# A change to a kernel

A Trainium2 kernel in raw Bass. Each change is traced through the code before it is run; then its result is given, and at the end why.

## The inputs

The reference program's inputs, by name, type and shape:

~~~text
x: float32 [12500, 256]
src: int32 [200000]
dst: int32 [200000]
edge_attr_96: float32 [200000, 96]
L0_gnn_u: float32 [8, 64]
L0_gnn_W1: float32 [608, 1024]
L0_gnn_b1: float32 [1024]
L0_gnn_W2: float32 [1024, 256]
L0_gnn_b2: float32 [256]
L1_gnn_W1: float32 [256, 256]
L1_gnn_att_src1: float32 [4, 64]
L1_gnn_att_dst1: float32 [4, 64]
L1_gnn_b1: float32 [256]
L1_gnn_W2: float32 [256, 256]
L1_gnn_att_src2: float32 [1, 256]
L1_gnn_att_dst2: float32 [1, 256]
L1_gnn_b2: float32 [256]
~~~

## The kernel

This version passes the check below. Parts that the changes do not touch are left out, as marked.

~~~python
import numpy as np
from contextlib import ExitStack, contextmanager
import concourse.bass as bass
from concourse import mybir
F32 = mybir.dt.float32
BF16 = mybir.dt.bfloat16
I32 = mybir.dt.int32
ALU = mybir.AluOpType
ACT = mybir.ActivationFunctionType
AX = mybir.AxisListType
P = 128
XF = 256
EF = 96
BIG = 1e30
LN_EPS = 1e-5
PAD_NODE = 1 << 20
GROUP = 28
TAPER = (14, 7, 7)
SLOTS = 4
class Shapes:
    def __init__(self, nodes, edges):
        self.N, self.E = nodes, edges
        self.NT = -(-nodes // (14 * P)) * 14
        self.NP = self.NT * P
        self.ET = -(-edges // (32 * P)) * 32
        self.EP = self.ET * P
        self.EA = -(-edges // P)
        self.EAP = self.EA * P
        body = self.EA - sum(TAPER)
        sizes = [body % GROUP] * (body % GROUP > 0) + [GROUP] * (body // GROUP) + list(TAPER)
        self.groups = []
        for n, size in enumerate(sizes):
            self.groups.append(Group(n, sum(sizes[:n]), size, sizes))
class Group:
    def __init__(self, n, first, size, sizes):
        self.n, self.first, self.size, self.end = n, first, size, first + size
        self.slot, self.use = n % SLOTS, n // SLOTS
        self.landed = 16 * sum(sizes[n % SLOTS:n + 1:SLOTS])
@contextmanager
def stage(nc, tag):
    used = []
    def sem(name):
        used.append(nc.alloc_semaphore(f"{tag}_{name}"))
        return used[-1]
    with ExitStack() as c:
        yield c, sem
    nc.clear_and_free_semaphores(used)
    nc.all_engine_barrier()
class Chain:
    def __init__(self, eng, sem):
        self.eng, self.sem, self.n = eng, sem, 0
    def __call__(self, ins):
        ins.then_inc(self.sem, 1)
        self.n += 1
        self.eng.wait_ge(self.sem, self.n)
def attention(nc, s, layer, H, keep, dr, io):
    EA = s.EA
    W = XF + 2 * H
    V = XF + H
    D = XF // H
    HP = H * P
# ... lines 62 to 68 stand in the diff
        pb = lambda n: c.enter_context(nc.psum_tensor(f"{n}{layer}", [P, 512], F32))
        rows = sb("rows_", [P, SLOTS, GROUP, W])
        ad = sb("ad_", [P, EA, H])
        own = sb("own_", [P, W])
        z = sb("z_", [P, GROUP, H])
        zm = sb("zm_", [P, GROUP, H])
        fw = sb("fw_", [P, H, GROUP])
        fa = sb("fa_", [P, H])
        fade = sb("fade_", [P, H])
        before = sb("before_", [P, V])
        diag = sb("diag_", [P, H, P])
        flows = sb("flows_", [P, H, P])
        flowsT = sb("flowsT_", [P, H, P])
        top = sb("top_", [P, H])
        new = sb("new_", [P, H])
# ... lines 84 to 89 stand in the diff
        lower = flows[:, 0, :]
        gath_in = [sem(f"gath_in{i}") for i in range(SLOTS)]
        stored = [sem(f"stored{i}") for i in range(SLOTS)]
# ... lines 93 to 103 stand in the diff
            if layer == 1:
                sp.dma_start(nat, runs(io["dst"][0:s.EAP])).then_inc(nat_in, 16)
                sp.dma_start(nat_prev, runs(io["dst_prev"][0:s.EAP])).then_inc(nat_in, 16)
            sp.wait_ge(keep["first_out"], 16 * s.NT * layer)
# ... lines 108 to 114 stand in the diff
        def _(p):
            p.indirect_dma_start(out=own[:, :], out_offset=None, in_=table,
                                 in_offset=bass.IndirectOffsetOnAxis(ap=keep["dst0"][:, 0:1], axis=0)).then_inc(own_in, 16)
            for g in groups:
                if layer == 1 and g.n == SLOTS - 1:
# ... lines 120 to 126 stand in the diff
                        out=rows[:, g.slot, k, :], out_offset=None, in_=table,
                        in_offset=bass.IndirectOffsetOnAxis(ap=keep["src"][:, e:e + 1], axis=0),
                    ).then_inc(gath_in[g.slot], 16)
            for i in range(SLOTS):
                p.wait_ge(stored[i], 16 * len(groups[i::SLOTS]))
            p.indirect_dma_start(out=fix[:, :], out_offset=None, in_=rows_out,
                                 in_offset=bass.IndirectOffsetOnAxis(ap=keep["head"][:, 0:1], axis=0)).then_inc(fix_in, 16)
            p.wait_ge(fixed, 1)
            p.indirect_dma_start(out=rows_out, out_offset=bass.IndirectOffsetOnAxis(ap=keep["head"][:, 0:1], axis=0),
                                 in_=fix[:, :], in_offset=None).then_inc(keep["sums_out"], 16)
        @block.tensor
        def _(pe):
            if layer == 1:
                pe.wait_ge(ends_ready, 1)
                pe.matmul(pB[:, 0:P], keep["ones"][:, :], diag[:, 0, :], start=True, stop=True).then_inc(ends_spread, 1)
            pe.wait_ge(tops_ready, 1)
            pe.matmul(pB[:, 0:HP], keep["ones"][:, :], diag[:, :, :].rearrange("p h q -> p (h q)"),
                      start=True, stop=True).then_inc(tops_spread, 1)
            pe.wait_ge(flows_ready, 2)
            for h in range(H):
# ... lines 147 to 153 stand in the diff
                          skip_group_check=True)
                mm = pe.matmul(pO[:, XF + h:XF + h + 1], flowsT[:, h, :], ends[:, XF + h:XF + h + 1], start=True, stop=True,
                               skip_group_check=True)
            mm.then_inc(carried, 1)
        @block.scalar
        def _(a):
            for g in groups:
                here = rows[:, g.slot, 0:g.size, :]
                a.wait_ge(zm_ready, g.n + 1)
                a.activation(here[:, :, XF:V], zm[:, 0:g.size, :], ACT.Exp).then_inc(w_ready, 1)
                if g.n:
# ... lines 165 to 175 stand in the diff
            a.wait_ge(flows_turned, 1)
            a.activation(flowsT[:, :, :].rearrange("p h q -> p (h q)"), pT[:, 0:HP], ACT.Copy).then_inc(flows_copied, 1)
        @block.vector
        def _(v):
            link = Chain(v, vec)
            def prepare():
                chain = Chain(v, ready)
                same, off = keep["same"], keep["off"]
                v.wait_ge(nat_in, 32)
                chain(v.tensor_tensor(same[:, :], nat, nat_prev, ALU.is_equal))
                chain(v.tensor_copy(small[:, 0:1], nat[:, EA - 1:EA]))
                chain(v.tensor_scalar(diag[:, 0, :], keep["ident"][:, :], small[:, 0:1], None, ALU.mult))
                v.sem_inc(ends_ready, 1)
                chain(v.tensor_tensor_scan(lead[:, 1:EA], same[:, 1:EA], same[:, 1:EA], 1.0, ALU.mult, ALU.min))
                chain(v.tensor_reduce(small[:, 1:2], lead[:, 1:EA], AX.X, ALU.add))
                chain(v.scalar_tensor_tensor(out=keep["head"][:, :], in0=keep["pidx"][:, :], scalar=float(EA), in1=small[:, 1:2],
                                             op0=ALU.mult, op1=ALU.add))
                chain(v.memset(same[:, 0:1], 0.0))
                chain(v.tensor_scalar(off[:, 0:EA], same[:, :], -1.0, BIG, ALU.add, ALU.mult))
                chain(v.memset(off[:, EA:EA + 1], -BIG))
                chain(v.tensor_scalar(lower, keep["iota"][:, :], keep["pidx"][:, :], None, ALU.is_lt))
                chain(v.tensor_copy(small[:, 2:3], nat[:, 0:1]))
                v.wait_ge(ends_spread, 1)
                chain(v.scalar_tensor_tensor(out=keep["flow"][:, :], in0=pB[:, 0:P], scalar=small[:, 2:3], in1=lower,
                                             op0=ALU.is_equal, op1=ALU.mult))
                chain(v.tensor_scalar(keep["flow"][:, :], keep["flow"][:, :], -1.0, BIG, ALU.add, ALU.mult))
                v.sem_inc(prepared, 1)
            def destination_scores():
                v.wait_ge(first_in, 16)
                v.wait_ge(own_in, 16)
                link(v.tensor_copy(ad[:, 0, :], own[:, V:W]))
                for h in range(H):
                    link(v.tensor_tensor_scan(ad[:, :, h], keep["same"][:, :], ad[:, :, h], 0.0, ALU.mult, ALU.add))
            def maxima(g):
                here, n = rows[:, g.slot, 0:g.size, :], g.size
                prev = rows[:, groups[g.n - 1].slot, groups[g.n - 1].size - 1, :]
                v.wait_ge(gath_in[g.slot], g.landed)
                link(v.tensor_tensor(z[:, 0:n, :], here[:, :, XF:V], ad[:, g.first:g.end, :], ALU.add))
                link(v.scalar_tensor_tensor(out=z[:, 0:n, :], in0=z[:, 0:n, :], scalar=0.2, in1=z[:, 0:n, :],
                                            op0=ALU.mult, op1=ALU.max))
                for h in range(H):
                    start = prev[:, V + h:V + h + 1] if g.n else -BIG
                    link(v.tensor_tensor_scan(fw[:, h, 0:n], keep["off"][:, g.first:g.end], z[:, 0:n, h], start, ALU.add, ALU.max))
                for h in range(H):
                    link(v.tensor_tensor_scan(here[:, ::-1, V + h], keep["off"][:, g.first + 1:g.end + 1][:, ::-1],
                                              fw[:, h, 0:n][:, ::-1], -BIG, ALU.add, ALU.max))
                v.tensor_tensor(zm[:, 0:n, :], z[:, 0:n, :], here[:, :, V:W], ALU.subtract).then_inc(zm_ready, 1)
                if g.n:
                    v.scalar_tensor_tensor(out=fa[:, :], in0=prev[:, V:W], scalar=keep["off"][:, g.first:g.first + 1],
                                           in1=here[:, 0, V:W], op0=ALU.add, op1=ALU.subtract).then_inc(fa_ready, 1)
            def weigh(g):
                here = rows[:, g.slot, 0:g.size, :]
                v.wait_ge(w_ready, g.n + 1)
                for k in range(0, by_vector[g.n], 4):
# ... lines 230 to 246 stand in the diff
                    e = g.first + k
                    if k < n:
# ... lines 249 to 263 stand in the diff
            destination_scores()
            for g in groups:
                maxima(g)
                if g is last:
                    done = Chain(v, vec_t)
                    v.tensor_tensor(diag[:, :, :], keep["ident"][:, :].unsqueeze(1).to_broadcast([P, H, P]),
                                    rows[:, g.slot, g.size - 1, V:W].unsqueeze(2).to_broadcast([P, H, P]), ALU.mult).then_inc(tops_ready, 1)
                weigh(g)
                chain_rows(g)
            v.wait_ge(tops_spread, 1)
            done(v.tensor_tensor(flows[:, :, :], pB[:, 0:HP].rearrange("p (h q) -> p h q", h=H),
                                 keep["flow"][:, :].unsqueeze(1).to_broadcast([P, H, P]), ALU.add))
            done(v.tensor_reduce(top[:, :], flows[:, :, :], AX.X, ALU.max))
            v.wait_ge(fix_in, 16)
            done(v.tensor_tensor(new[:, :], fix[:, V:W], top[:, :], ALU.max))
            v.tensor_tensor(flows[:, :, :], flows[:, :, :], new[:, :].unsqueeze(2).to_broadcast([P, H, P]),
                            ALU.subtract).then_inc(exponents, 1)
            v.tensor_tensor(old[:, :], fix[:, V:W], new[:, :], ALU.subtract).then_inc(exponents, 1)
            v.wait_ge(exponents, 2)
            done(v.tensor_copy(fix[:, V:W], new[:, :]))
            v.wait_ge(flows_ready, 2)
            done(v.tensor_tensor(fix[:, 0:XF].rearrange("p (h d) -> p h d", h=H), fix[:, 0:XF].rearrange("p (h d) -> p h d", h=H),
                                 old[:, :].unsqueeze(2).to_broadcast([P, H, D]), ALU.mult))
            done(v.tensor_tensor(fix[:, XF:V], fix[:, XF:V], old[:, :], ALU.mult))
            v.wait_ge(carried, 1)
            v.tensor_tensor(fix[:, 0:V], fix[:, 0:V], pO[:, 0:V], ALU.add).then_inc(fixed, 1)
            v.wait_ge(fixed, 1)
class At:
    def __init__(self, turn, k, per=2):
        self.turn, self.k, self.per = turn, k, per
        self.n = turn * per + k
        self.par = k % 2
        self.slot = k % per
        self.half = turn + k // per
    def plus(self, d):
        return At(self.turn, self.k + d, self.per)
def steps(eng, first, loop_first, loop_end, end, step, per=2):
    for n in range(first, loop_first):
        step(At(0, n, per), n)
    turns = max(0, (loop_end - loop_first) // per)
    if turns:
        with eng.Fori(0, turns) as turn:
            for k in range(per):
                step(At(turn, loop_first + k, per), None)
    for n in range(loop_first + per * turns, end):
        step(At(0, n, per), n)
def edge_chains(nc, s, io, dr, keep):
    NT, NP, ET = s.NT, s.NP, s.ET
    JB = 14
    NBL = NT // JB
    COUNTS = 3
    EW = s.EP // P
    G = next(g for g in range(16, 0, -1) if EW % g == 0)
    GB = G // 2
    BW = EW // 2
    BLOCKS = s.EP // 2
    NS = s.NT // 2
    HID = io["w1"].shape[1]
    HC = HID // P
    GF = io["u"].shape[1]
    N2 = 2 * P
    XB = 3
    NG = EW // G
    BUFS = 3
    with stage(nc, "edge_chains") as (c, sem):
        sb = lambda n, sh, dt=F32: c.enter_context(nc.sbuf_tensor(n, sh, dt))
        last_all = sb("last_all", [P, ET])
        ea = sb("ea", [P, BUFS, G, EF])
        duo = sb("duo", [P, 2, 2, GB, EF])
        run = sb("run", [P, BUFS, GB, 2, EF])
        begin = sb("begin_e", [P, 2, EF])
        last_run = sb("last_run", [P, 2, EF])
        nat = sb("nat", [P, EW], I32)
        nat_prev = sb("nat_prev", [P, EW], I32)
        same = sb("same_e", [P, EW])
        joins = sb("joins", [P, BW])
        parts_off = sb("parts_off", [P, BW])
        cut = sb("cut_e", [P, 2])
        count_i = sb("count_i", [P, EW], I32)
        place = last_all[:, 0:EW]
# ... lines 344 to 358 left out
        carry = sb("carry_e", [P, 2, EF])
        fix = keep["als"][:, :, :].rearrange("p j h -> p (j h)")[:, 0:2 * EF].rearrange("p (m f) -> p m f", m=2)
        pU = [c.enter_context(nc.psum_tensor(f"pU{i}", [P, 512], F32)) for i in range(3)]
        pE = pU[0][0:EF, :].rearrange("p (m e) -> p m e", m=4)
        pC = pU[1][:, 0:2 * EF].rearrange("p (m f) -> p m f", m=2)
        pB = pU[2][:, 0:HC]
# ... lines 365 to 375 left out
        end = sb("end", [P, NT])
# ... lines 377 to 384 left out
        rows = sb("dst_rows", [P, 2, JB, P], I32)
# ... lines 386 to 401 left out
        pT = c.enter_context(nc.psum_tensor("pT_pre", [P, 2, N2], F32))
        pH = [c.enter_context(nc.psum_tensor(f"pH{i}", [P, 512], F32)) for i in range(4)]
# ... lines 404 to 412 left out
        nat_in, counted, masked, chained = sem("nat_in"), sem("counted"), sem("masked"), sem("chained")
# ... lines 414 to 423 left out
        block = c.enter_context(nc.Block())
        LAST = (NG - 1) % BUFS
        eav = io["ea"].rearrange("(p e) f -> p e f", p=P)
        runv = dr["rows"][0:BLOCKS, :].rearrange("(p b) f -> p b f", p=P)
# ... lines 428 to 441 left out
        def _(sp):
# ... lines 443 to 457 left out
            for q in range(2):
                sp.dma_start(dr["rows"][BLOCKS + q * P:BLOCKS + (q + 1) * P, :],
                             begin[:, :, :].rearrange("p m f -> p (m f)")).then_inc(blank_out, 16)
            for g in range(NG):
                if g == NG - 1:
                    sp.wait_ge(chained, 2 * GB * g + GB)
                    sp.dma_start(runv[:, g * GB:g * GB + GB // 2, :], run[:, g % BUFS, 0:GB // 2, :, :]
                                 .rearrange("p b m f -> p b (m f)")).then_inc(stored[g % BUFS], 16)
                    sp.wait_ge(chained, 2 * GB * (g + 1))
                    sp.dma_start(runv[:, g * GB + GB // 2:(g + 1) * GB, :], run[:, g % BUFS, GB // 2:GB, :, :]
                                 .rearrange("p b m f -> p b (m f)")).then_inc(stored[g % BUFS], 16)
                    continue
# ... lines 470 to 472 left out
                sp.wait_ge(chained, 2 * GB * (g + 1))
# ... lines 474 to 486 left out
        def _(a):
            def statistics(n):
# ... lines 489 to 492 left out
                for t in range(2):
                    a.activation(junk[:, t, :], x[:, q, t, :], ACT.Copy, accum_out=total[:, q, t:t + 1]).then_inc(totals, 1)
                a.wait_ge(totals, 4 * n + 2)
                a.activation(mean[:, q, :], total[:, q, :], ACT.Copy, scale=-1.0 / XF).then_inc(means, 1)
# ... lines 497 to 510 left out
            def turned_rows(n):
# ... lines 512 to 514 left out
                a.activation(hT[:, n % 2, :, :], pT[:, :, :], ACT.Copy).then_inc(t_copied, 1)
# ... lines 516 to 533 left out
            for i, (c0, w) in enumerate(SPREADS):
                a.wait_ge(spread, i + 1)
                a.activation(last_all[:, c0:c0 + w], pU[i % 2][:, 0:w], ACT.Copy).then_inc(spread_copied, 1)
# ... lines 537 to 558 left out
        def _(g):
# ... lines 560 to 571 left out
            for b in range(NBL):
# ... lines 573 to 575 left out
                for q in range(JB):
                    g.indirect_dma_start(
                        out=rows[:, b % 2, q, :], out_offset=None, in_=tiles_of("dst"),
# ... lines 579 to 585 left out
            g.indirect_dma_start(out=fix[:, :, :].rearrange("p m f -> p (m f)"), out_offset=None, in_=dr["rows"],
                                 in_offset=bass.IndirectOffsetOnAxis(ap=head_i[:, 0:1], axis=0)).then_inc(fix_in, 16)
            g.wait_ge(fixed, 2)
            g.indirect_dma_start(out=dr["rows"], out_offset=bass.IndirectOffsetOnAxis(ap=head_i[:, 0:1], axis=0),
                                 in_=fix[:, :, :].rearrange("p m f -> p (m f)"), in_offset=None).then_inc(keep["fix_out"], 16)
        @block.tensor
        def _(pe):
            pe.wait_ge(w_in, 16 * 4)
            for k in range(HC):
                mm = pe.matmul(pB[:, k:k + 1], w1u[:, k * P:(k + 1) * P], u0[:, :], start=True, stop=True,
# ... lines 596 to 603 left out
            def counts(n):
                if n == TURN_AT:
                    pe.wait_ge(end_ready, 1)
                    pe.transpose(pU[0][0:NT, 0:P], end[:, :], keep["ident"][:, :]).then_inc(end_turned, 1)
# ... lines 608 to 613 left out
            def turn(n):
# ... lines 615 to 617 left out
                for t in range(2):
                    for i in range(2):
                        mm = pe.transpose(pT[:, i, t * P:(t + 1) * P], hrow[:, n % 2, t, i * P:(i + 1) * P], keep["ident"][:, :])
# ... lines 621 to 646 left out
            for m in range(2):
                mm = pe.transpose(pC[:, m, :], carryT[:, m, 0:P], keep["ident"][0:EF, 0:EF])
            mm.then_inc(back, 1)
        @block.vector
        def _(v):
# ... lines 652 to 660 left out
            v.tensor_tensor(same[:, :], nat[:, :], nat_prev[:, :], ALU.is_equal).then_inc(masked, 1)
            v.memset(joins[:, 0:1], 0.0).then_inc(masked, 1)
            v.wait_ge(masked, 5)
            v.tensor_tensor(joins[:, 1:BW], same[:, 1:EW - 1:2], same[:, 2:EW:2], ALU.mult).then_inc(masked, 1)
            v.tensor_scalar(cut[:, 0:1], same[:, 0:1], -1.0, BIG, ALU.add, ALU.mult).then_inc(masked, 1)
            v.tensor_scalar(cut[:, 1:2], same[:, EW - 1:EW], -1.0, BIG, ALU.add, ALU.mult).then_inc(masked, 1)
# ... lines 667 to 682 left out
            def edges_of_tile(b):
                js = slice(b * JB, (b + 1) * JB)
                v.wait_ge(rows_in[b % 2], 16 * JB * (b // 2 + 1))
                v.tensor_tensor(le[:, :, :], rows[:, b % 2, :, :], node[:, js].unsqueeze(2).to_broadcast([P, JB, P]),
# ... lines 687 to 690 left out
            def ends():
                done(v.scalar_tensor_tensor(out=end[:, :], in0=full_i[:, :], scalar=float(P), in1=part[:, :],
                                            op0=ALU.mult, op1=ALU.add))
                v.sem_inc(end_ready, 1)
                done(v.tensor_scalar(endm[:, :], end[:, :], -1.0, 0.0, ALU.add, ALU.max))
# ... lines 696 to 709 left out
            def blocks_of_nodes():
                cnt = keep["cnt"]
                done(v.tensor_tensor(first_f[:, :], end[:, :], cnt[:, :], ALU.subtract))
                done(v.tensor_copy(keep["gather"][:, 1, :], first_f[:, :]))
                done(v.tensor_copy(half_i[:, 1, :], end[:, :]))
# ... lines 715 to 725 left out
                done(v.tensor_tensor(keep["first"][:, :], at_row[:, :], beyond[:, :], ALU.add))
# ... lines 727 to 729 left out
                done(v.scalar_tensor_tensor(out=lone[:, 1, :], in0=half[:, 1, :], scalar=-2.0, in1=end[:, :],
# ... lines 731 to 734 left out
            def heads_of_runs():
                link = Chain(v, headed)
                v.wait_ge(counted, 3)
                link(v.scalar_tensor_tensor(out=place[:, 1:EW], in0=same[:, 1:EW], scalar=float(EW), in1=count_i[:, 1:EW],
# ... lines 739 to 751 left out
                link(v.tensor_tensor(whole[:, 0:1], whole[:, 0:1], same[:, 0:1], ALU.mult))
# ... lines 753 to 773 left out
            def pairs_of_edges(g):
                v.wait_ge(ea_in[g % BUFS], 16 * (g // BUFS + 1))
                if g >= 2:
                    v.wait_ge(chained, 2 * GB * (g - 1))
                for m, op in enumerate((ALU.add, ALU.max)):
                    v.tensor_tensor(duo[:, g % 2, m, :, :], ea[:, g % BUFS, 0:G:2, :], ea[:, g % BUFS, 1:G:2, :],
                                    op).then_inc(paired, 1)
            pairs_of_edges(0)
            for e in range(BW):
# ... lines 783 to 785 left out
                if k == 0 and g == 1:
                    v.wait_ge(bias_ready, 1)
                    v.tensor_tensor(b1[:, :], b1[:, :], pB[:, :], ALU.add).then_inc(bias_added, 1)
# ... lines 789 to 796 left out
                for m, (by, op0, op1) in enumerate(((joins, ALU.mult, ALU.add), (parts_off, ALU.add, ALU.max))):
                    before = begin[:, m, :] if e == 0 else run[:, (e - 1) // GB % BUFS, (e - 1) % GB, m, :]
                    if e:
                        v.wait_ge(chained, 2 * e + m - 1)
                    v.scalar_tensor_tensor(out=run[:, g % BUFS, k, m, :], in0=before, scalar=by[:, e:e + 1],
                                           in1=duo[:, g % 2, m, k, :], op0=op0, op1=op1).then_inc(chained, 1)
# ... lines 803 to 806 left out
            v.wait_ge(chained, 2 * BW)
            v.tensor_scalar(last_run[:, 0, :], run[:, LAST, GB - 1, 0, :], same[:, EW - 1:EW], None,
# ... lines 809 to 821 left out
            v.tensor_copy(carry[:, :, :], pC[:, :, :]).then_inc(masked, 1)
            v.wait_ge(masked, 13)
            v.wait_ge(fix_in, 16)
            v.scalar_tensor_tensor(out=fix[:, 0, :], in0=carry[:, 0, :], scalar=same[:, 0:1], in1=fix[:, 0, :],
                                   op0=ALU.mult, op1=ALU.add).then_inc(fixed, 1)
            v.scalar_tensor_tensor(out=fix[:, 1, :], in0=carry[:, 1, :], scalar=cut[:, 0:1], in1=fix[:, 1, :],
# ... lines 828 to 835 left out
def node_mlp(nc, s, io, dr, keep):
    NT, NS = s.NT, s.NT // 2
    HID = io["w1"].shape[1]
    HC = HID // P
    H = 4
# ... lines 841 to 843 left out
    R = 3 * EF - 2 * P
    EA = s.EA
    BACK = 6
    with stage(nc, "node_mlp") as (c, sem):
        sb = lambda n, sh, dt=F32: c.enter_context(nc.sbuf_tensor(n, sh, dt))
        pb = lambda n: c.enter_context(nc.psum_tensor(n, [P, 512], F32))
# ... lines 850 to 883 left out
        zeros = sb("zeros", [P, EA])
        dst0 = sb("dst0", [P, 1], I32)
        pF0, pM2, pG, pGo = pb("pF0"), pb("pM2"), pb("pG_"), pb("pGo")
        pF1 = pG
        pM1 = [pb(f"pM1{i}") for i in range(4)]
# ... lines 889 to 911 left out
        block = c.enter_context(nc.Block())
# ... lines 913 to 918 left out
        def all_steps(eng, step, first=-1):
            steps(eng, first, LOOP, LOOP_END, NS + 1, step)
        @block.sync
        def _(sp):
# ... lines 923 to 926 left out
            def step(at, n):
# ... lines 928 to 936 left out
                prev = at.plus(-1)
                if n is None or n >= 1:
                    sp.wait_ge(x1b_ready, prev.n + 1)
                    sp.dma_start(tile2(x1v, prev.n), x1b[:, prev.par, :, :]).then_inc(x1_out[prev.par], 16)
                    sp.wait_ge(go_copied, prev.n * 2 + 3)
                    sp.dma_start(tile2(gv, prev.n), grow[:, prev.par, :, :]).then_inc(g_out[prev.par], 16)
# ... lines 943 to 951 left out
            for h in range(H):
                sp.dma_start(first1[:, h * EA:(h + 1) * EA], zeros[:, :]).then_inc(zeros_out, 16)
# ... lines 954 to 963 left out
        def _(g):
# ... lines 965 to 971 left out
            def last_pairs(n):
                for t in range(2):
                    g.indirect_dma_start(
                        out=agg[:, n % 2, t, :], out_offset=None, in_=dr["rows"],
                        in_offset=bass.IndirectOffsetOnAxis(ap=keep["gather"][:, 0, 2 * n + t:2 * n + t + 1], axis=0),
                    ).then_inc(agg_in[n % 2], 16)
            def scores_to_edges(n):
                for j in range(2 * n, 2 * n + 2):
                    g.wait_ge(ald_ready, j + 1)
                    g.indirect_dma_start(
                        out=dr["first1"], out_offset=bass.IndirectOffsetOnAxis(ap=keep["first"][:, j:j + 1], axis=0),
# ... lines 983 to 999 left out
        def _(pe):
# ... lines 1001 to 1008 left out
            def step(at, n):
                nxt, prev = at.plus(1), at.plus(-1)
                mlp = n is None or 0 <= n < NS
                if mlp:
                    pe.wait_ge(t_copied, at.n + 2)
                    pe.wait_ge(m1_added, at.n * KK + 2)
                    for h in range(2):
                        for kk in range(KK):
                            rows = slice(kk * R, (kk + 1) * R)
                            pe.matmul(pM1[kk][:, h * N2:(h + 1) * N2], w1r[rows, h, :], fT[rows, at.par, 2, :],
# ... lines 1019 to 1021 left out
                if n is None or n >= 1:
                    pe.wait_ge(h1_ready, prev.n * 2 + 2)
# ... lines 1024 to 1039 left out
                if n is None or n >= 1:
                    pe.wait_ge(gt_copied, prev.n + 2)
# ... lines 1042 to 1045 left out
                for t in range(2):
                    if n == 1 and t == 0:
                        pe.wait_ge(projected, 1)
                    if n is None or n >= 1:
                        pe.wait_ge(go_copied, prev.n * 2 + (t + 1))
# ... lines 1051 to 1066 left out
        def _(a):
# ... lines 1068 to 1079 left out
            def step(at, n):
                nxt, prev = at.plus(1), at.plus(-1)
                mlp = n is None or 0 <= n < NS
                if n is None or n >= 1:
                    roots(prev, 1)
# ... lines 1085 to 1088 left out
                if n is None or n >= 1:
                    normal(prev, 1, x1[:, prev.par, :, :], h1[:, :, :], h1_ready)
# ... lines 1091 to 1109 left out
        def _(v):
# ... lines 1111 to 1187 left out
            def step(at, n):
                nxt, prev = at.plus(1), at.plus(-1)
# ... lines 1190 to 1192 left out
                if back:
                    result(prev, None if n is None else n - 1)
# ... lines 1195 to 1199 left out
                if back:
                    inverse(prev, 1)
# ... lines 1202 to 1210 left out
                if back:
                    v.wait_ge(gt_ready, prev.n + 1)
# ... lines 1213 to 1220 left out
                if back:
                    for t in range(2):
                        v.wait_ge(go_ready, prev.n * 2 + (t + 1))
                        if t == 0 and (n is None or n >= 3):
                            v.wait_ge(g_out[prev.par], prev.half * 16)
                        v.tensor_copy(keep["ald"][:, bass.ds(prev.n * 2 + t, 1), :].rearrange("p o h -> p (o h)"),
                                      pGo[:, XF + H:WG]).then_inc(ald_ready, 1)
                        v.tensor_copy(keep["als"][:, bass.ds(prev.n * 2 + t, 1), :].rearrange("p o h -> p (o h)"),
                                      pGo[:, XF:XF + H])
                        if n is not None and t == 0 and prev.n == 0:
                            v.wait_ge(g1b_in, 16)
                            v.wait_ge(g1b_filled, 1)
                        v.tensor_tensor(grow[:, prev.par, t, :], pGo[:, 0:WG], g1b[:, :], ALU.add).then_inc(go_copied, 1)
                        if t == 0 and (n is None or n + 2 < NS):
                            joined_edges(at.plus(2), None if n is None else n + 2)
                if back:
                    biased(prev, None if n is None else n - 1)
# ... lines 1238 to 1259 left out
class Shares:
    def __init__(self, nc, c, sem, s, layer, H, keep, dr):
        self.s, self.H, self.keep = s, H, keep
        self.W = XF + 2 * H
        self.CH = 2 * PER
        self.rows = dr[f"sums{layer}"]
        sb = lambda n, sh: c.enter_context(nc.sbuf_tensor(f"{n}_c{layer}", sh, F32))
# ... lines 1267 to 1271 left out
        self.layer = layer
    def gather(self, g, n):
        for u in range(2):
            j = 2 * n + u
            g.indirect_dma_start(
                out=self.acc[:, n // PER % 2, j % self.CH, :], out_offset=None, in_=self.rows,
# ... lines 1278 to 1280 left out
        s, H, keep = self.s, self.H, self.keep
# ... lines 1282 to 1286 left out
        H, js = self.H, slice(ch * self.CH, (ch + 1) * self.CH)
# ... lines 1288 to 1299 left out
        H, js = self.H, slice(ch * self.CH, (ch + 1) * self.CH)
        ga, gb, den = self.shares[:, 0, js, :], self.shares[:, 1, js, :], self.den[:, :, :]
        both = self.shares[:, :, js, :].rearrange("p m j h -> p m (j h)")
# ... lines 1303 to 1307 left out
def close_first(nc, s, H, io, dr, keep):
    NT, NS = s.NT, s.NT // 2
# ... lines 1310 to 1312 left out
    BUFS = 4
    with stage(nc, "close_first") as (c, sem):
        sb = lambda n, sh, dt=F32: c.enter_context(nc.sbuf_tensor(f"{n}_c1", sh, dt))
        pb = lambda n: c.enter_context(nc.psum_tensor(f"{n}_c1", [P, 512], F32))
# ... lines 1317 to 1326 left out
        pT = [pb("pT0"), pb("pT1")]
        pO = [c.enter_context(nc.psum_tensor(f"pO{i}_c1", [P, 2, 512], F32)) for i in range(2)]
# ... lines 1329 to 1334 left out
        block = c.enter_context(nc.Block())
# ... lines 1336 to 1339 left out
        def _(sp):
            sp.dma_start(wg[:, :, :], dr["wg2"]).then_inc(w_in, 16)
            for n in range(NS + 2):
                if n < BUFS:
                    sp.dma_start(hrow[:, n, :, :], hv[n][:, :, 0:XF]).then_inc(own_in[n], 16)
                elif n < NS:
# ... lines 1346 to 1353 left out
        def _(g):
# ... lines 1355 to 1357 left out
            for n in range(NS):
# ... lines 1359 to 1362 left out
                for j in (2 * n, 2 * n + 1):
                    g.indirect_dma_start(
                        out=dr["first2"], out_offset=bass.IndirectOffsetOnAxis(ap=keep["first"][:, j:j + 1], axis=0),
                        in_=keep["ald"][:, j, 0:1], in_offset=None).then_inc(keep["first_out"], 16)
        @block.tensor
        def _(pe):
            pe.wait_ge(w_in, 16)
            for n in range(1, NS + 2):
                m = n - 1
                if m < NS:
# ... lines 1373 to 1375 left out
                    for i in range(2):
                        for u in range(2):
                            mm = pe.transpose(pT[m % 2][:, i * N2 + u * P:i * N2 + (u + 1) * P],
# ... lines 1379 to 1381 left out
                if m >= 0:
# ... lines 1383 to 1385 left out
                    for u in range(2):
                        for i in range(2):
                            mm = pe.matmul(pO[m % 2][:, u, 0:WG], h2T[:, m % 2, i, u * P:(u + 1) * P], wg[:, i, :],
# ... lines 1389 to 1391 left out
        def _(a):
            sh.exp(a, 0)
            for n in range(1, NS + 2):
                m = n - 1
                if m < NS:
# ... lines 1397 to 1401 left out
                    a.activation(below[:, m % 2, :, :], pT[m % 2][:, :].rearrange("p (i e) -> p i e", i=2), ACT.Relu,
# ... lines 1403 to 1406 left out
                if m >= 0:
# ... lines 1408 to 1410 left out
                    a.activation(two(keep["als"], m)[:, :, 0:1], pO[m % 2][:, :, XF:XF + 1], ACT.Copy)
                    a.activation(two(keep["ald"], m)[:, :, 0:1], pO[m % 2][:, :, XF + 1:XF + 2], ACT.Copy).then_inc(ald_ready, 1)
                    a.activation(grow[:, m % BUFS, :, :], pO[m % 2][:, :, 0:WG], ACT.Copy).then_inc(o_copied, 1)
        @block.vector
        def _(v):
# ... lines 1416 to 1418 left out
            for n in range(NS + 1):
# ... lines 1420 to 1438 left out
                if m >= 0:
# ... lines 1440 to 1442 left out
                    v.scalar_tensor_tensor(out=h2T[:, m % 2, :, :], in0=ex[:, m % 2, :, :], scalar=-1.0,
                                           in1=pT[m % 2][:, :].rearrange("p (i e) -> p i e", i=2),
                                           op0=ALU.add, op1=ALU.max).then_inc(h2_ready, 1)
def close_last(nc, s, H, io, dr, keep):
    NT, NS = s.NT, s.NT // 2
    BUFS = 6
    with stage(nc, "close_last") as (c, sem):
        sb = lambda n, sh, dt=F32: c.enter_context(nc.sbuf_tensor(f"{n}_c2", sh, dt))
# ... lines 1451 to 1458 left out
        block = c.enter_context(nc.Block())
# ... lines 1460 to 1508 left out
def setup(nc, s, keep):
    with stage(nc, "setup") as (c, sem):
        diag = c.enter_context(nc.sbuf_tensor("diag", [P, P], I32))
        cols = c.enter_context(nc.sbuf_tensor("cols", [P, P], I32))
        filled = sem("filled")
        block = c.enter_context(nc.Block())
# ... lines 1515 to 1526 left out
def gnn_layer_then_gat(nc, s, io):
    H1, H2 = io["g1_src"].shape[0], io["g2_src"].shape[0]
    dram = lambda n, sh, dt=F32: nc.dram_tensor(n, sh, dt).ap()
    dr = dict(rows=dram("rows_d", [s.EP // 2 + 2 * P, 2 * EF]), pre=dram("pre_d", [s.NT // 2, P, io["w1"].shape[1] // P, 2 * P]),
              x1=dram("x1_d", [s.NP, XF]), wg2=dram("wg2_d", [P, 2, XF + 2]))
    for layer, H in ((1, H1), (2, H2)):
        dr[f"table{layer}"] = dram(f"table{layer}_d", [s.NP, XF + 2 * H])
        dr[f"sums{layer}"] = dram(f"sums{layer}_d", [s.EAP, XF + 2 * H])
        dr[f"first{layer}"] = dram(f"first{layer}_d", [s.EAP + s.NP, H])
    with ExitStack() as c:
        sb = lambda n, sh, dt=F32: c.enter_context(nc.sbuf_tensor(n, sh, dt))
        keep = dict(ident=sb("k_ident", [P, P]), iota=sb("k_iota", [P, P], BF16), ones=sb("k_ones", [P, P]),
                    cnt=sb("k_cnt", [P, s.NT]), pidx=sb("k_pidx", [P, 1]),
                    als=sb("k_als", [P, s.NT, H1]), ald=sb("k_ald", [P, s.NT, H1]),
                    gather=sb("k_gather", [P, 3, s.NT], I32), first=sb("k_first", [P, s.NT], I32),
                    src=sb("k_src", [P, s.EA], I32), dst0=sb("k_dst0", [P, 1], I32), head=sb("k_head", [P, 1], I32),
                    same=sb("k_same", [P, s.EA]), off=sb("k_off", [P, s.EA + 1]), flow=sb("k_flow", [P, P]))
        for name in ("fix_out", "first_out", "sums_out"):
            keep[name] = c.enter_context(nc.semaphore(name))
        setup(nc, s, keep)
        with ExitStack() as c2:
            keep["lone"] = c2.enter_context(nc.sbuf_tensor("k_lone", [P, 4, s.NT], F32))
# ... lines 1549 to 1580 left out
~~~

## The check

Each version is built for the chip and then run in the instruction-level simulator with its race detector on. The run must end, and the outputs must be finite and agree with the reference within bounds. A version can fail by a data race, a semaphore race, a deadlock, NaN or inf, wrong values, a read of memory that it has not written, or a refusal by the build. The simulator fills memory that was never written with NaN and refuses most reads of bytes that still belong to an earlier tile.

## Change 1, to the kernel above

~~~diff
--- before.py
+++ after.py
@@ -62,7 +62,9 @@
     groups = s.groups
     last = groups[-1]
     table, rows_out, first = dr[f"table{layer}"], dr[f"sums{layer}"], dr[f"first{layer}"]
-    by_vector = [0 if H == 1 else 4 * max(1, round(0.43 * g.size / 4)) for g in groups]
+    by_vector = [0 if H == 1 else min(g.size // 4 * 4, 4 * max(1, round(0.72 * g.size / 4))) for g in groups]
+    duos = [-(-g.size // 2) for g in groups]
+    first_duo = [sum(duos[:g.n]) for g in groups]
     by_scalar = [g.size - n for g, n in zip(groups, by_vector)]
     with stage(nc, f"attention{layer}") as (c, sem):
         sb = lambda n, sh, dt=F32: c.enter_context(nc.sbuf_tensor(f"{n}{layer}", sh, dt))
@@ -84,6 +86,7 @@
         old = sb("old_", [P, H])
         fix = sb("fix_", [P, W])
         pB, pT, pO = pb("pB_"), pb("pT_"), pb("pO_")
+        pC = c.enter_context(nc.psum_tensor(f"pC_{layer}", [P, 4, 512], F32))
         spare = rows[:, SLOTS - 1, :, :].rearrange("p k w -> p (k w)")
         nat, nat_prev = spare[:, 0:EA].bitcast(I32), spare[:, EA:2 * EA].bitcast(I32)
         lead, small = spare[:, 2 * EA:3 * EA], spare[:, 3 * EA:3 * EA + 4]
@@ -93,11 +96,13 @@
         own_in, first_in, nat_in = sem("own_in"), sem("first_in"), sem("nat_in")
         ready, ends_ready, ends_spread, prepared = sem("ready"), sem("ends_ready"), sem("ends_spread"), sem("prepared")
         vec, zm_ready, fa_ready, w_ready, fade_ready = sem("vec_"), sem("zm_ready"), sem("fa_ready"), sem("w_ready"), sem("fade_ready")
-        weighed_dve, weighed_act, chained = sem("weighed_dve"), sem("weighed_act"), sem("chained")
+        weighed_dve, weighed_act, chained, copied = sem("weighed_dve"), sem("weighed_act"), sem("chained"), sem("copied")
         tops_ready, tops_spread, fix_in, exponents, flows_ready = (sem(n) for n in ("tops_ready", "tops_spread", "fix_in", "exponents", "flows_ready"))
         flows_turned, flows_copied, carried, vec_t, fixed = (sem(n) for n in ("flows_turned", "flows_copied", "carried", "vec_t", "fixed"))
         block = c.enter_context(nc.Block())
         runs = lambda view: view.rearrange("(p e) -> p e", p=P)
+        def running(g, k):
+            return pC[:, (first_duo[g.n] + k // 2) % 2 * 2 + k % 2, 0:V]
         outv = rows_out.rearrange("(p e) f -> p (e f)", p=P)
         @block.sync
         def _(sp):
@@ -108,7 +113,7 @@
             sp.dma_start(ad[:, :, :].rearrange("p e h -> p (e h)"),
                          first[0:s.EAP, :].rearrange("(p e) h -> p (e h)", p=P)).then_inc(first_in, 16)
             for g in groups:
-                sp.wait_ge(chained, g.end - 1)
+                sp.wait_ge(copied, first_duo[g.n] + duos[g.n])
                 sp.dma_start(outv[:, g.first * W:g.end * W],
                              rows[:, g.slot, 0:g.size, :].rearrange("p k w -> p (k w)")).then_inc(stored[g.slot], 16)
         @block.gpsimd
@@ -120,7 +125,8 @@
                     p.wait_ge(prepared, 1)
                 if g.use:
                     p.wait_ge(stored[g.slot], 16 * g.use)
-                    p.wait_ge(chained, groups[g.n - SLOTS].end)
+                    p.wait_ge(zm_ready, g.n - SLOTS + 2)
+                    p.wait_ge(fa_ready, g.n - SLOTS + 1)
                 for k in range(g.size):
                     e = g.first + k
                     p.indirect_dma_start(
@@ -147,7 +153,7 @@
                 mm = pe.transpose(pT[:, h * P:(h + 1) * P], flows[:, h, :], keep["ident"][:, :])
             mm.then_inc(flows_turned, 1)
             pe.wait_ge(flows_copied, 1)
-            pe.wait_ge(chained, EA - 1)
+            pe.wait_ge(copied, sum(duos))
             ends = rows[:, last.slot, last.size - 1, :]
             for h in range(H):
                 pe.matmul(pO[:, h * D:(h + 1) * D], flowsT[:, h, :], ends[:, h * D:(h + 1) * D], start=True, stop=True,
@@ -165,11 +171,24 @@
                     a.wait_ge(fa_ready, g.n)
                     a.activation(fade[:, :], fa[:, :], ACT.Exp).then_inc(fade_ready, 1)
                 a.wait_ge(w_ready, g.n + 1)
-                for k in range(by_vector[g.n], g.size):
+                def weigh(k):
                     for h in range(H):
                         part = here[:, k, h * D:(h + 1) * D]
                         ins = a.activation(part, part, ACT.Copy, scale=here[:, k, XF + h:XF + h + 1])
                     ins.then_inc(weighed_act, 1)
+                left = list(range(by_vector[g.n], g.size))
+                ahead = 4 if H == 1 else 0
+                for k in left[:ahead]:
+                    weigh(k)
+                left = left[ahead:]
+                for d in range(duos[g.n]):
+                    n = min(2, g.size - 2 * d)
+                    a.wait_ge(chained, g.first + 2 * d + n)
+                    bank = (first_duo[g.n] + d) % 2 * 2
+                    a.activation(here[:, 2 * d:2 * d + n, 0:V], pC[:, bank:bank + n, 0:V], ACT.Copy).then_inc(copied, 1)
+                    for k in left[:2]:
+                        weigh(k)
+                    left = left[2:]
             a.wait_ge(exponents, 2)
             a.activation(flows[:, :, :], flows[:, :, :], ACT.Exp).then_inc(flows_ready, 1)
             a.activation(old[:, :], old[:, :], ACT.Exp).then_inc(flows_ready, 1)
@@ -230,17 +249,17 @@
                     part = here[:, k:k + 4, 0:XF].rearrange("p k (h d) -> p k h d", h=H)
                     by = here[:, k:k + 4, XF:V].unsqueeze(3).to_broadcast([P, 4, H, D])
                     v.tensor_tensor(part, part, by, ALU.mult).then_inc(weighed_dve, 1)
-            def carry(g, prev, to):
+            def carry(g, prev, row, to):
                 v.wait_ge(fade_ready, g.n)
                 if H == 1:
-                    v.scalar_tensor_tensor(out=to, in0=prev, scalar=fade[:, 0:1], in1=to, op0=ALU.mult,
+                    v.scalar_tensor_tensor(out=to, in0=prev, scalar=fade[:, 0:1], in1=row, op0=ALU.mult,
                                            op1=ALU.add).then_inc(chained, 1)
                     return
                 v.tensor_tensor(before[:, 0:XF].rearrange("p (h d) -> p h d", h=H), prev[:, 0:XF].rearrange("p (h d) -> p h d", h=H),
                                 fade[:, :].unsqueeze(2).to_broadcast([P, H, D]), ALU.mult).then_inc(vec, 1)
                 link.n += 1
                 link(v.tensor_tensor(before[:, XF:V], prev[:, XF:V], fade[:, :], ALU.mult))
-                v.tensor_tensor(to, to, before[:, :], ALU.add).then_inc(chained, 1)
+                v.tensor_tensor(to, row, before[:, :], ALU.add).then_inc(chained, 1)
             def chain_rows(g):
                 here, n = rows[:, g.slot, 0:g.size, :], by_vector[g.n]
                 for k in range(g.size):
@@ -249,15 +268,19 @@
                         v.wait_ge(weighed_dve, sum(by_vector[:g.n]) // 4 + (k // 4 + 1))
                     else:
                         v.wait_ge(weighed_act, sum(by_scalar[:g.n]) + (k - n + 1))
+                    if e:
+                        v.wait_ge(chained, e)
+                    duo = first_duo[g.n] + k // 2
+                    if k % 2 == 0 and duo >= 2:
+                        v.wait_ge(copied, duo - 1)
+                    row, to = here[:, k, 0:V], running(g, k)
                     if e == 0:
-                        continue
-                    if e > 1:
-                        v.wait_ge(chained, e - 1)
-                    to = here[:, k, 0:V]
-                    if k == 0:
-                        carry(g, rows[:, groups[g.n - 1].slot, groups[g.n - 1].size - 1, 0:V], to)
+                        v.tensor_copy(to, row).then_inc(chained, 1)
+                    elif k == 0:
+                        before_it = groups[g.n - 1]
+                        carry(g, running(before_it, before_it.size - 1), row, to)
                     else:
-                        v.scalar_tensor_tensor(out=to, in0=here[:, k - 1, 0:V], scalar=keep["same"][:, e:e + 1], in1=to,
+                        v.scalar_tensor_tensor(out=to, in0=running(g, k - 1), scalar=keep["same"][:, e:e + 1], in1=row,
                                                op0=ALU.mult, op1=ALU.add).then_inc(chained, 1)
             if layer == 1:
                 prepare()
~~~

### Trace

1. The hunks, in order.
   - `by_vector` has a new fraction and a cap. `duos` and `first_duo` are new.
   - `pC_` is a new PSUM tensor `[P, 4, 512]` F32.
   - Semaphore `copied` and helper `running(g, k)` (bank from duo parity and row parity) are new.
   - SP stores wait on `copied` instead of `chained`.
   - The gpsimd reuse guard swaps `chained` for `zm_ready` and `fa_ready`.
   - The PE wait before reading `ends` moves to `copied`.
   - ScalarE interleaves weighing with copies from `pC` to `rows`.
   - `carry` takes `row` and `to` separately.
   - `chain_rows` writes `pC`, counts row 0, and waits on `copied` once per duo.

2. PSUM space: `pB`, `pT` and `pO` take one bank each and `pC` takes four, so 7 of 8. A row is V = 260 fp32 (1040 bytes) for H = 4 and 257 for H = 1, so each row fits its own bank. SBUF gains no tensor. `copied` comes from `sem(...)`, so `stage` clears it between layers.

3. Operand legality. The chain's `scalar_tensor_tensor` has in0 in `pC`, in1 in `rows`, a scalar in SBUF and an fp32 output in `pC`. `carry` for H = 4 reads `prev` from PSUM with `fade` in SBUF, then adds `row` and `before`, both SBUF. No VectorE instruction has two PSUM tensor inputs, which is the limit in the Trainium skill's PSUM page. The ScalarE copy reads `pC[:, bank:bank + n, 0:V]` over up to two banks, and the skill's advanced details allow one instruction to read several banks. This closes.

4. `chained` counts. At e = 0, `v.tensor_copy(to, row).then_inc(chained, 1)` brings it to 1. Row e waits `chained >= e` and leaves e + 1. `carry` with H = 4 increments `chained` once, at its last add; its other increments go to `vec`, with `link.n += 1` matching. ScalarE waits `g.first + 2 * d + n`: d = 0 of group 0 waits 2, meaning rows 0 and 1. The last duo of a size-7 group has n = 1 and waits `g.first + 7 = g.end`. Total EA. The counts agree.

5. Bank reuse. Duo 0 uses banks 0 and 1, duo 1 banks 2 and 3, duo 2 banks 0 and 1 again. Duo 2's first row waits `copied >= 1`, so duo 0 has been read out. In general duo D waits for copies 0..D-2. Does the odd row escape the guard? It follows the guarded even row on the same queue. VectorE's own read of the old bank is behind `v.wait_ge(chained, e)`. Across groups, size 7 gives 4 duos and the last has only k = 6; `running(before_it, 6)` picks parity `(first_duo + 3) % 2`, row bank 0, where it was written. The next group's first duo takes the other pair. Closed by `v.wait_ge(copied, duo - 1)`.

6. ScalarE overwriting `rows`. The copy of duo d writes columns 0:V of rows 2d and 2d+1, after `chained` shows both raw rows consumed. Later rows take their predecessor from `running(g, k - 1)`, so nothing needs the raw row again. `maxima(g+1)` reads the last row at V:W only; the copy stops at V. The weights at XF:V were read by VectorE's `weigh` and ScalarE's scaling before the chain, through `weighed_dve` or `weighed_act`. No overlap remains.

7. Can ScalarE weighing and copying block each other? H = 1: `by_vector` is 0, `ahead` is 4. Before copy d, rows up to 4 + 2d - 1 are weighed and the chain needs 2d + 1. In size 28 that holds for d = 0, 6 and 13.
   H = 4, size 28: round(5.04) = 5, so VectorE takes 20 and 8 are left for ScalarE. Copies 0..9 need only VectorE rows, and rows 20..27 are weighed after copies 0..3. Size 14: round(2.52) = 3 gives 12, and rows 12 and 13 are weighed after copy 0, needed by copy 6. Size 7: 4, with rows 4 and 5 after copy 0 and row 6 after copy 1, while copy 2 needs rows 4 and 5. All rows get weighed, so later sums in `weighed_act` agree.

8. A short first group. For H = 4 and size 1 to 3, `g.size // 4 * 4` is 0, `ahead` is 0, and copy 0 waits for a row that ScalarE weighs only afterwards. That is a hang, but only if `(EA - 28) % 28` is 1, 2 or 3. EA comes from the edge count. Size 4 or more has `by_vector >= 4` and is safe. This stays conditional.

9. VectorE against ScalarE progress. VectorE at duo D needs copy D-2, whose chain rows are already issued. At a group boundary ScalarE finishes the last copy, then waits `zm_ready`; VectorE reaches `maxima(g+1)` without needing that last copy. No cycle.

10. Gather reuse. Group 4 reuses slot 0: `stored[0] >= 16`, `zm_ready >= 2`, `fa_ready >= 1`. The readers of group 0's last row outside its own group are `maxima(1)`'s scans, linked before its zm increment (the second), and its `fa` instruction, the first increment. In middle group 10 the waits are zm 8 and fa 7, exactly `maxima(7)`. The carry now reads `pC`, so the old wait on `chained` is not needed for it. The store of group g-4 covers `copied`, hence every row read. Gpsimd cannot starve: group g needs only group g-3 gathered.

11. Stores and PE. Group 0 of size 28 stores at `copied >= 14`. ScalarE had waited `zm_ready`, so V:W is settled too. PE reads `ends` after `copied >= sum(duos)`. Gpsimd's `fix` gather follows all `stored` waits.

12. Small buffers. `fade` for g+1 is written after `fa_ready`, which VectorE raises after `chain_rows(g)`, whose `carry` use is behind chain waits. For groups of one row, the completion of `carry` is seen by ScalarE's copy wait before the next fade. `fa` is rewritten after `fade_ready` has been waited in `carry`. `zm` is rewritten after `w_ready`.

13. Bank collisions. When duo D's second row completes, ScalarE's copy of D reads both its banks, and VectorE's first row of D+1 reads `running(g, k - 1)`, the second of those banks. Both are released by the same `chained` value, and nothing orders them. The skill's PSUM page says ScalarE-read with VectorE-read on one bank and quadrant raises `PSUM_COLLISION` on silicon. These are two reads of the same bytes; no write overlaps them. VectorE writes go to the other pair of banks by step 5. In the byte sense of a race, two reads do not conflict; the bank rule is broken on hardware. Whether the detector counts read against read is not settled by the printed lines.

14. Values. The recurrence is unchanged: previous result times `same` or `fade`, plus the weighted row, in fp32, only held in `pC` and copied out exactly by ScalarE.

15. Weighing. The read-read bank sharing of step 13 is the largest risk and would be met first, in group 0 of layer 1. The hang of step 8 needs a particular remainder. All byte-level accesses are ordered. The riskiest new access is the reuse of a `pC` bank, closed by `v.wait_ge(copied, duo - 1)`. The forecast is a pass in the simulator, with a real reservation about the bank reads.

Verdict before the run: it passes the check (chance of passing: 61 in 100).

### Result

The version failed with a data race.

~~~text
PsumBankConflict: PSUM bank conflict (core 0): Activation READ(pC_1) and the earlier DVE READ(pC_1) both use PSUM bank 4, partitions 0-31, and nothing orders them: the earlier instruction is DVE instruction #4215 and engine Activation is only synchronized with DVE instructions through #4214.
Prior Instruction I-23183 : DVE TensorScalarPtr wait:S[attention1_chained]>=2 out=[dt.float32@pC_1_set+1024:[[2048, 128], [1, 260]]] in=[dt.float32@pC_1_set+512:[[2048, 128], [1, 260]], dt.float32@k_same_set+2:[[1563, 128], [1, 1]], dt.float32@rows_1_set+528:[[29568, 128], [1, 260]]] op0=AluOpType.mult reverse0=False op1=AluOpType.add reverse1=False apply_transpose=False is_tensor_scalar_addr=False is_scalar_tensor_tensor=True is_tensor_tensor_scan=False negate_second_output=False  update:S[attention1_chained]++1
Current Instruction I-19462 : ACT Activation wait:S[attention1_chained]>=2 out=[dt.float32@rows_1_set:[[29568, 128], [264, 2], [1, 260]]] in=[dt.float32@pC_1_set:[[2048, 128], [512, 2], [1, 260]], 0, 1, 0] func=ActivationFunctionType.Copy  update:S[attention1_copied]++1
~~~

## Trying a fix

Step 13 found it. The current Activation READ(pC_1) is copy 0, `pC[:, 0:2]`; the prior DVE instruction #4215 is row 2, reading bank index 1 (`pC_1_set+512`) and writing index 2. Both wait for `chained` at 2; ScalarE is synchronized only through #4214.

~~~diff
--- before.py
+++ after.py
@@ -184,5 +184,5 @@
                 for d in range(duos[g.n]):
                     n = min(2, g.size - 2 * d)
-                    a.wait_ge(chained, g.first + 2 * d + n)
+                    a.wait_ge(chained, min(g.first + 2 * d + 3, g.end))
                     bank = (first_duo[g.n] + d) % 2 * 2
                     a.activation(here[:, 2 * d:2 * d + n, 0:V], pC[:, bank:bank + n, 0:V], ACT.Copy).then_inc(copied, 1)
@@ -272,5 +272,7 @@
                         v.wait_ge(chained, e)
                     duo = first_duo[g.n] + k // 2
-                    if k % 2 == 0 and duo >= 2:
+                    if g.n and k == 0:
+                        v.wait_ge(copied, duo)
+                    elif k % 2 == 0 and duo >= 2:
                         v.wait_ge(copied, duo - 1)
                     row, to = here[:, k, 0:V], running(g, k)
~~~

Inside a group each copy now follows the next duo's first row, the last reader of its banks; at a group boundary `carry` waits for the last copy instead. Later rows use the other pair. The new risk is a hang, since copy d needs row 2d + 2 weighed: H = 1 has rows through 2d + 3, and for H = 4 sizes 28, 23, 14 and 7 work out. A fault hidden later remains possible. Chance of passing: 85 in 100.

The patched version passed the check.

The run confirms the two waits together: the bank conflict is gone and no hang or wrong value appeared, though the version was not run on a chip. The patch cures the fault. It gives up the overlap of a copy with the next duo's first row. "Later rows use the other pair" holds only for the next duo's second row: row 2d + 4 writes the copy's banks again and is held by `v.wait_ge(copied, duo - 1)`. Waiting in VectorE for `copied >= duo` at each duo would also order the pair. The group-boundary wait was not tested alone.

## Why change 1 failed

The rule is in the Trainium skill's PSUM page: two engines may not touch one bank and quadrant at once, reads included. Before the change the running rows stayed in SBUF `rows`, so the chain used no PSUM bank.

At a group's end `v.wait_ge(fade_ready, g.n)` already places `carry` after the last copy, because the fade comes later in ScalarE's queue. The patch's group-boundary wait therefore adds no order; the changed ScalarE wait is what removes the fault. A chip can meet the fault whenever the two reads overlap in time: that page measured ScalarE-read with VectorE-read raising `PSUM_COLLISION` on 20 of 20 executes, with readers mostly getting wrong data.

The trace in hindsight. Step 13 cited the collision and then let "two reads do not conflict" and doubt about the detector decide, although the rule it cited counts reads against reads. That was enough to forecast the failure. Step 5 closed bank reuse for writes only; its reads needed the same check. Step 15's "All byte-level accesses are ordered" tested the wrong unit.

Step 11 took group 0 as size 28, and step 7 tried only sizes 28, 14 and 7. The message's stride 1563 for `k_same_set` gives EA = 1563 and (1563 - 28) % 28 = 23, so group 0 has 23 rows and its store waits for 12 copies, not 14. Step 8's hang therefore cannot occur at this shape. The patched version leaves `by_vector` alone, so it keeps that latent limit.

To carry over. When a running value moves into PSUM and a second engine copies it out, check every pair of accesses by different engines per bank and quadrant, reads against reads included. The next step's read of the last value, across group ends too, must be ordered with the copy.
